# A change to a kernel

A Trainium2 kernel in raw Bass. Each change is traced through the code before it is run; then its result is given, and at the end why.

## The inputs

From the reference program:

~~~python
kernel_name = 'mk_adaln_ffn_d1_seqx_r2_61f93a'
_drawn_inputs = setup_inputs
def setup_inputs(seed: int=0):
    np.random.seed(seed)
    _w = jnp.asarray
    def _rec_inputs():
        import jax
        import jax.numpy as jnp
        _rk = jax.random.key(seed)
        x = -7.109e-05 + 0.9999 * jax.random.normal(jax.random.fold_in(_rk, 1), (8, 512, 2048), jnp.float32)
        _lenS = 512 - jax.random.randint(jax.random.fold_in(_rk, 7), (8,), 0, max(1, 512 // 4) + 1, jnp.int32)
        _lenS2 = 512 - jax.random.randint(jax.random.fold_in(_rk, 8), (8,), 0, max(1, 512 // 4) + 1, jnp.int32)
        itok_B_4_50 = jax.random.randint(jax.random.fold_in(_rk, 11), (8,), 4, 51, jnp.int32)
        return (x, itok_B_4_50)
    x, itok_B_4_50 = _rec_inputs()
    def _L0_cond_setup():
        import jax, jax.numpy as jnp
        import numpy as np
        RANK = 16
        ALPHA = 16.0
        SCALING = ALPHA / RANK
        key = jax.random.key(seed)
        k1, k2, k3, k4 = jax.random.split(key, 4)
        batch, n_tok, d_in, d_out, n_adapters, rank = (8, 1024, 2048, 2048, 64, RANK)
        x = jax.random.normal(k1, (batch, n_tok, d_in), dtype=jnp.float32)
        A = jax.random.normal(k2, (n_adapters, d_out, rank), dtype=jnp.float32) * 0.02
        B = jax.random.normal(k3, (n_adapters, rank, d_in), dtype=jnp.float32)
        adapter_ids = jax.random.randint(k4, (batch,), 0, n_adapters, dtype=jnp.int32)
        return {'x': x, 'A': A, 'B': B, 'adapter_ids': adapter_ids}
    _L0_cond_all = _L0_cond_setup()
    _L0_cond_in = {k: v for k, v in _L0_cond_all.items() if k in ('A', 'B')}
    del _L0_cond_all
    def _L0_ffn_setup():
        import jax, jax.numpy as jnp
        import numpy as np
        BATCH, TOK, DIM, OUT = (4, 1024, 2048, 2048)
        E, R, TOP_K = (8, 16, 2)
        SCALING = 16.0 / R
        key = jax.random.key(seed)
        ks = jax.random.split(key, 6)
        return {'x': jax.random.normal(ks[0], (BATCH, TOK, DIM), dtype=jnp.float32), 'W_base': jax.random.normal(ks[1], (OUT, DIM), dtype=jnp.float32) / np.sqrt(DIM), 'b_base': jax.random.normal(ks[2], (OUT,), dtype=jnp.float32) * 0.01, 'W_gate': jax.random.normal(ks[3], (E, DIM), dtype=jnp.float32) * 0.01, 'A': jax.random.normal(ks[4], (E, R, DIM), dtype=jnp.float32) / np.sqrt(DIM), 'B': jax.random.normal(ks[5], (OUT, OUT // OUT * R * 0 + R), dtype=jnp.float32)[None].repeat(E, 0) * 0.0 + jax.random.normal(ks[5], (E, OUT, R), dtype=jnp.float32) * 0.02}
    _L0_ffn_all = _L0_ffn_setup()
    _L0_ffn_in = {k: v for k, v in _L0_ffn_all.items() if k in ('W_base', 'b_base', 'W_gate', 'A', 'B')}
    del _L0_ffn_all
    return {'x': x, 'itok_B_4_50': itok_B_4_50, 'L0_cond_A': _L0_cond_in['A'], 'L0_cond_B': _L0_cond_in['B'], 'L0_ffn_W_base': _L0_ffn_in['W_base'], 'L0_ffn_b_base': _L0_ffn_in['b_base'], 'L0_ffn_W_gate': _L0_ffn_in['W_gate'], 'L0_ffn_A': _L0_ffn_in['A'], 'L0_ffn_B': _L0_ffn_in['B']}
def setup_inputs(seed=0):
    import zlib
    import numpy as np
    out = dict(_drawn_inputs(seed))
    spreads = {}
    factors = {'L0_ffn_b_base': 8.0}
    for name, (base, spread) in spreads.items():
        noise = np.random.default_rng([zlib.crc32(name.encode()), seed]).standard_normal(out[name].shape)
        drawn = base * np.exp(spread * noise) if base else spread * noise
        out[name] = jnp.asarray(drawn.astype(out[name].dtype))
    for name, factor in factors.items():
        out[name] = (out[name] * factor).astype(out[name].dtype)
    return out
~~~

## The kernel

This version passes the check below.

~~~python
from contextlib import ExitStack
import concourse.bass as bass
from concourse import mybir
F32 = mybir.dt.float32
BF16 = mybir.dt.bfloat16
I32 = mybir.dt.int32
ALU = mybir.AluOpType
ACT = mybir.ActivationFunctionType
AX_X = mybir.AxisListType.X
P = 128
BATCH, TOK, DIM = 8, 512, 2048
RANK = 16
EXPERTS = 8
CH = DIM // P
QUARTERS = 4
QW = DIM // QUARTERS
QC = CH // QUARTERS
STRIPS = 4
SUB = TOK // P
PARTS = 3
HOLD = RANK + EXPERTS
SPREAD = RANK + 2 * EXPERTS
TOP_K = 2
TIE = 2.0 ** -120
EG = EXPERTS * RANK + EXPERTS
QUAD = P // 4
PAIR = 2 * RANK
ROUNDS = BATCH // STRIPS
X_SLOTS = 12
B_SLOTS = 2
Z_SLOTS = 3
WARM_UP = 6
SP_GATHERS, ACT_GATHERS, POOL_GATHERS = (0, 1, 2), (3, 4, 5), (6, 7)
def place(b):
    return 2 * (b % STRIPS) + b // STRIPS
def quarters(b, *which):
    return [(b, q) for q in which]
def chunks(b, first, end):
    return [(b, c) for c in range(first, end)]
STORE_ORDER = (quarters(0, 0, 1, 2) + quarters(1, 0, 1, 2) + quarters(2, 0, 1) + quarters(0, 3) + quarters(1, 3)
               + quarters(2, 2, 3) + [(b, q) for b in range(3, BATCH) for q in range(QUARTERS)])
X_SLOT = {}
X_TURN = {}
for k in range(BATCH * QUARTERS):
    at = divmod(k, QUARTERS)
    X_SLOT[at] = k if k < X_SLOTS else X_SLOT[STORE_ORDER[k - X_SLOTS]]
    X_TURN[at] = 1 if k < X_SLOTS else X_TURN[STORE_ORDER[k - X_SLOTS]] + 1
OUT_ORDER = (chunks(0, 0, 12) + chunks(1, 0, 12) + chunks(2, 0, 8) + chunks(0, 12, 16) + chunks(1, 12, 16)
             + chunks(2, 8, 16) + [(b, c) for b in range(3, BATCH) for c in range(CH)])
OUT_BANK = ([0, 1, 2, 3, 4, 0, 1, 2, 4, 0, 1, 2]
            + [3, 0, 1, 2, 4, 0, 1, 2, 3, 4, 0, 1]
            + [2, 3, 0, 1, 2, 3, 0, 1] + [4, 5, 2, 3] + [0, 1, 4, 5]
            + [4, 5, 0, 1, 2, 3, 4, 5]
            + [0, 1, 2, 3, 4, 5, 0, 1, 2, 3, 4, 5, 0, 1, 2, 3]
            + [4, 5, 0, 1, 4, 5, 0, 1, 2, 3, 4, 5, 0, 1, 2, 3]
            + [(4 + n) % 6 for n in range((BATCH - 5) * CH)])
OUT_NUMBER = {at: n for n, at in enumerate(OUT_ORDER)}
OUT_BEFORE = [max([m for m in range(n) if OUT_BANK[m] == OUT_BANK[n]], default=None) for n in range(BATCH * CH)]
SETS = [(0, 0), (1, 0), (2, 0), (0, 1), (3, 0), (1, 1), (2, 1), (3, 1)]
def adaln_ffn_kernel(nc, xT, ids, A, B, WT, bias, EgT, BeT, fold, spread, block8, rank_desc, ident, out):
    with ExitStack() as ctx:
        def sb(name, shape, dt=F32):
            return ctx.enter_context(nc.sbuf_tensor(name, shape, dt))
        def ps(name):
            return ctx.enter_context(nc.psum_tensor(name, [P, TOK], F32))
        def sem(name):
            return ctx.enter_context(nc.semaphore(name))
        x_sb = sb("x_sb", [P, X_SLOTS, QC, TOK])
        m_sb = sb("m_sb", [P, ROUNDS, QUARTERS, STRIPS, QW])
        w_ring = m_sb[:, 1, :, :, :]
        early = m_sb[:, 0, 2:4, :, :].rearrange("p q s n -> p (q s n)")
        eg_sb = early[:, 0:CH * EG].rearrange("p (c n) -> p c n", c=CH)
        own_at = CH * EG
        ranks_sb = early[:, own_at:own_at + P]
        heads_sb = early[:, own_at + P:own_at + P + BATCH * SPREAD].rearrange("p (b h) -> p b h", b=BATCH)
        ht_at = own_at + P + BATCH * SPREAD
        ht_sb = early[:, ht_at:ht_at + P]
        block8_sb = early[:, ht_at + P:ht_at + 2 * P].rearrange("p (i r) -> p i r", r=RANK)
        desc_at = ht_at + 2 * P
        desc_raw = early[:, desc_at:desc_at + SUB * EXPERTS].rearrange("p (s e) -> p s e", s=SUB)
        lg_at = desc_at + (SUB + 2) * EXPERTS
        spread_sb = early[:, lg_at:lg_at + RANK]
        desc2 = early[:, desc_at + SUB * EXPERTS:desc_at + (SUB + 2) * EXPERTS].rearrange("p (k e) -> p k e", k=2)
        a_raw = m_sb[:, 0, 1, :, :].rearrange("p s n -> p (s n)").rearrange("p (b c r) -> p b c r", b=BATCH, c=CH)
        a_sb = sb("a_sb", [P, CH, BATCH, RANK])
        b_raw = sb("b_raw", [P, B_SLOTS, CH, RANK])
        b_sb = sb("b_sb", [P, B_SLOTS, CH, 2, RANK])
        be_sb = sb("be_sb", [P, DIM])
        g_sb = sb("g_sb", [P, QUARTERS, QW])
        bias_sb = sb("bias_sb", [P, CH])
        ids_sb = sb("ids_sb", [1, BATCH], I32)
        fold_raw = sb("fold_raw", [P, ROUNDS, P], BF16)
        fold_sb = sb("fold_sb", [P, ROUNDS, P])
        mask_sb = sb("mask_sb", [P, 2, RANK])
        hd_sb = sb("hd_sb", [P, BATCH, 2, RANK])
        head_sb = sb("head_sb", [P, BATCH, HOLD])
        desc_sb = sb("desc_sb", [P, STRIPS, EXPERTS])
        ident_sb = sb("ident_sb", [P, P])
        bx_sb = sb("bx_sb", [P, TOK])
        z_sb = sb("z_sb", [P, SUB, EXPERTS, RANK])
        zt_sb = sb("zt_sb", [P, Z_SLOTS, TOK])
        ties = sb("ties", [P, STRIPS, EXPERTS, EXPERTS])
        shift_sb = sb("shift_sb", [P, SUB, EXPERTS])
        exp_sb = sb("exp_sb", [P, SUB, EXPERTS])
        apart = sb("apart", [P, SUB, EXPERTS, EXPERTS])
        goes_first = apart
        ahead = sb("ahead", [P, SUB, EXPERTS, EXPERTS])
        rank_sb = sb("rank_sb", [P, SUB, EXPERTS])
        kept = sb("kept", [P, SUB, EXPERTS])
        route = sb("route", [P, SUB, EXPERTS])
        top = sb("top", [P, SUB])
        total = sb("total", [P, SUB])
        share = sb("share", [P, SUB])
        out_ps = [ps(f"out_ps{i}") for i in range(4)]
        g_ps = [ps(f"g_ps{i}") for i in range(2)]
        bx_ps = ps("bx_ps")
        tok_ps = ps("tok_ps")
        out_bank = out_ps + g_ps
        m_bank = [out_ps] * 4 + [g_ps + [tok_ps, bx_ps]] + [out_ps] * 3
        hl_ps = tok_ps[:, 0:EG]
        h_ps = bx_ps[:, 0:P]
        heads_ps = tok_ps[:, 0:BATCH * SPREAD]
        head_ps = heads_ps.rearrange("p (b h) -> p b h", b=BATCH)
        hold_ps = tok_ps[:, 0:SUB * HOLD].rearrange("p (s h) -> p s h", s=SUB)
        ids_loaded = sem("ids_loaded")
        a_loaded = sem("a_loaded")
        a_pooled = sem("a_pooled")
        be_loaded = sem("be_loaded")
        eg_loaded = sem("eg_loaded")
        consts_loaded = sem("consts_loaded")
        ident_loaded = sem("ident_loaded")
        b_loaded = [sem(f"b_loaded{i}") for i in range(B_SLOTS)]
        b_ready = sem("b_ready")
        a_dve = sem("a_dve")
        a_act = sem("a_act")
        w_loaded = [sem(f"w_loaded{i}") for i in range(QUARTERS)]
        x_loaded = [sem(f"x_loaded{i}") for i in range(X_SLOTS)]
        x_stored = [sem(f"x_stored{i}") for i in range(X_SLOTS)]
        w_used = sem("w_used")
        warm_ready = sem("warm_ready")
        desc_step = sem("desc_step")
        tables_ready = sem("tables_ready")
        own_ready = sem("own_ready")
        hl_done = sem("hl_done")
        ht_ready = sem("ht_ready")
        lg_ready = sem("lg_ready")
        h_done = sem("h_done")
        hd_ready = sem("hd_ready")
        head_done = sem("head_done")
        head_ready = sem("head_ready")
        g_ready = sem("g_ready")
        m_done = sem("m_done")
        m_ready = sem("m_ready")
        bx_done = sem("bx_done")
        bx_ready = sem("bx_ready")
        hold_done = sem("hold_done")
        step = sem("step")
        shifted = sem("shifted")
        exp_ready = sem("exp_ready")
        z_ready = sem("z_ready")
        zt_done = sem("zt_done")
        zt_ready = sem("zt_ready")
        out_done = sem("out_done")
        out_ready = sem("out_ready")
        N_CONSTS = 6
        block = ctx.enter_context(nc.Block())
        def gather_a(eng, b, loaded):
            index = eng.value_load(ids_sb[0:1, b:b + 1], min_val=0, max_val=A.shape[0] - 1)
            p = place(b)
            eng.dma_start(a_raw[:, p:p + 1, :, :], A[bass.ds(index, 1)].rearrange("a p c r -> p a c r")).then_inc(loaded, 16)
        def pack_a(s, copy):
            part = slice(s * QC, (s + 1) * QC)
            return copy(a_sb[:, part, :, :], a_raw[:, :, part, :].rearrange("p b c r -> p c b r"))
        def x_chunk(b, c):
            return x_sb[:, X_SLOT[b, c // QC], c % QC, :]
        @block.sync
        def _(sp):
            sp.dma_start(ids_sb[:, :], ids).then_inc(ids_loaded, 16)
            def load_w(q, s):
                if q > 0:
                    sp.wait_ge(w_used, (q - 1) * QUARTERS + s + 1)
                sp.dma_start(w_ring[:, s, :, :], WT[q, s]).then_inc(w_loaded[s], 16)
            load_w(0, 0)
            sp.wait_ge(ids_loaded, 16)
            for b in SP_GATHERS:
                gather_a(sp, b, a_loaded)
            for s in range(1, QUARTERS):
                load_w(0, s)
            def load_b(b):
                slot = b % B_SLOTS
                index = sp.value_load(ids_sb[0:1, b:b + 1], min_val=0, max_val=B.shape[0] - 1)
                if b >= B_SLOTS:
                    sp.wait_ge(b_ready, b - B_SLOTS + 1)
                sp.dma_start(b_raw[:, slot:slot + 1, :, :], B[bass.ds(index, 1)].rearrange("a p c r -> p a c r")).then_inc(b_loaded[slot], 16)
            def load_x(b, q):
                sp.dma_start(x_sb[:, X_SLOT[b, q], :, :], xT[b, q]).then_inc(x_loaded[X_SLOT[b, q]], 16)
            sp.dma_start(eg_sb, EgT).then_inc(eg_loaded, 16)
            load_w(1, 0)
            sp.dma_start(be_sb[:, :], BeT).then_inc(be_loaded, 16)
            load_w(1, 1)
            load_b(0)
            load_x(0, 0)
            load_w(1, 2)
            load_x(0, 1)
            load_w(1, 3)
            load_x(0, 2)
            load_w(2, 0)
            load_x(0, 3)
            load_w(2, 1)
            load_b(1)
            load_x(1, 0)
            load_w(2, 2)
            load_x(1, 1)
            load_w(2, 3)
            load_x(1, 2)
            load_x(1, 3)
            load_w(3, 0)
            load_b(2)
            load_x(2, 0)
            load_w(3, 1)
            load_x(2, 1)
            load_w(3, 2)
            load_x(2, 2)
            load_w(3, 3)
            load_x(2, 3)
            stores = [0] * X_SLOTS
            def store(b, q, pieces=(QC,)):
                slot = X_SLOT[b, q]
                c = 0
                for n in pieces:
                    sp.wait_ge(out_ready, OUT_NUMBER[b, q * QC + c + n - 1] + 1)
                    sp.dma_start(out[b, q, :, c:c + n, :], x_sb[:, slot, c:c + n, :]).then_inc(x_stored[slot], 16)
                    c += n
                    stores[slot] += 1
            def refill(k):
                slot = X_SLOT[STORE_ORDER[k]]
                b, q = divmod(k + X_SLOTS, QUARTERS)
                sp.wait_ge(x_stored[slot], 16 * X_TURN[STORE_ORDER[k]])
                if q == 0:
                    load_b(b)
                load_x(b, q)
            REFILLS = BATCH * QUARTERS - X_SLOTS
            for k, (b, q) in enumerate(STORE_ORDER):
                if k == BATCH * QUARTERS - 1:
                    store(b, q, (QC // 2,) + (1,) * (QC // 2))
                elif b >= BATCH - 2:
                    store(b, q, (QC // 2,) * 2)
                else:
                    store(b, q)
                if 0 < k <= REFILLS:
                    refill(k - 1)
            for slot in range(X_SLOTS):
                sp.wait_ge(x_stored[slot], 16 * stores[slot])
        @block.gpsimd
        def _(pool):
            pool.wait_ge(ids_loaded, 16)
            for b in POOL_GATHERS:
                gather_a(pool, b, a_pooled)
            pool.wait_ge(consts_loaded, 16 * N_CONSTS)
            pool.tensor_copy(fold_sb[:, :, :], fold_raw[:, :, :]).then_inc(tables_ready, 1)
            for k in range(2):
                pool.tensor_copy(desc2[:, k, :], desc_raw[:, 0, :]).then_inc(desc_step, 1)
            pool.wait_ge(desc_step, 2)
            doubled = desc2.rearrange("p k e -> p (k e)")
            for s in range(STRIPS):
                pool.tensor_copy(desc_sb[:, s, :], doubled[:, EXPERTS - 2 * s:2 * EXPERTS - 2 * s]).then_inc(desc_step, 1)
            for b in range(BATCH):
                slot = b % B_SLOTS
                pool.wait_ge(b_loaded[slot], 16 * (b // B_SLOTS + 1))
                if b >= B_SLOTS:
                    pool.wait_ge(bx_done, b - B_SLOTS + 1)
                pool.tensor_copy(b_sb[:, slot, :, :, :], b_raw[:, slot, :, :].unsqueeze(2).to_broadcast([P, CH, 2, RANK])).then_inc(b_ready, 1)
        @block.scalar
        def _(act):
            act.wait_ge(ids_loaded, 16)
            for b in ACT_GATHERS:
                gather_a(act, b, a_loaded)
            act.dma_start(ident_sb[:, :], ident).then_inc(ident_loaded, 16)
            act.dma_start(bias_sb[:, :], bias).then_inc(consts_loaded, 16)
            act.dma_start(fold_raw[0:PARTS * QUAD, :, :], fold).then_inc(consts_loaded, 16)
            act.dma_start(fold_raw[PARTS * QUAD:P, :, :], fold[0:QUAD]).then_inc(consts_loaded, 16)
            act.dma_start(block8_sb, block8).then_inc(consts_loaded, 16)
            act.dma_start(desc_raw, rank_desc).then_inc(consts_loaded, 16)
            act.dma_start(spread_sb, spread).then_inc(consts_loaded, 16)
            act.wait_ge(a_loaded, 16 * (BATCH - len(POOL_GATHERS)))
            act.wait_ge(a_pooled, 16 * len(POOL_GATHERS))
            for s in (1, 3):
                pack_a(s, lambda o, i: act.activation(o, i, ACT.Copy)).then_inc(a_act, 1)
            def copy_g(q):
                act.wait_ge(w_used, (q + 1) * QUARTERS)
                act.activation(g_sb[:, q, :], g_ps[q % 2][:, :], ACT.Copy).then_inc(g_ready, 1)
            def copy_m(q, g):
                n = SETS.index((q, g))
                act.wait_ge(m_done, n + 1)
                for s in range(STRIPS):
                    act.activation(m_sb[:, g, q, s, :], m_bank[n][s][:, :], ACT.Copy).then_inc(m_ready, 1)
            def copy_bx(b):
                act.wait_ge(bx_done, b + 1)
                if b > 0:
                    act.wait_ge(hold_done, b)
                act.activation(bx_sb[:, :], bx_ps[:, :], ACT.Copy).then_inc(bx_ready, 1)
            def exp(b):
                act.wait_ge(shifted, b + 1)
                act.activation(exp_sb[:, :, :], shift_sb[:, :, :], ACT.Exp).then_inc(exp_ready, 1)
            def copy_zt(b):
                act.wait_ge(zt_done, b + 1)
                act.activation(zt_sb[:, b % Z_SLOTS, :], bx_ps[:, :], ACT.Copy).then_inc(zt_ready, 1)
            copy_g(0)
            copy_m(0, 0)
            copy_g(1)
            copy_m(1, 0)
            copy_bx(0)
            exp(0)
            copy_g(2)
            copy_zt(0)
            copy_bx(1)
            copy_m(2, 0)
            exp(1)
            copy_zt(1)
            copy_bx(2)
            copy_m(0, 1)
            exp(2)
            copy_zt(2)
            copy_g(3)
            copy_m(3, 0)
            copy_bx(3)
            copy_m(1, 1)
            exp(3)
            copy_zt(3)
            copy_bx(4)
            copy_m(2, 1)
            exp(4)
            copy_zt(4)
            copy_bx(5)
            copy_m(3, 1)
            exp(5)
            copy_zt(5)
            for b in range(6, BATCH):
                copy_bx(b)
                exp(b)
                copy_zt(b)
        @block.vector
        def _(dve):
            for t in range(SUB):
                dve.memset(z_sb[:, t, :, :], 0.0).then_inc(warm_ready, 1)
            dve.wait_ge(a_loaded, 16 * (BATCH - len(POOL_GATHERS)))
            dve.wait_ge(a_pooled, 16 * len(POOL_GATHERS))
            for s in (0, 2):
                pack_a(s, dve.tensor_copy).then_inc(a_dve, 1)
            dve.wait_ge(consts_loaded, 16 * N_CONSTS)
            dve.tensor_scalar(ranks_sb.rearrange("p (k r) -> p k r", r=RANK), spread_sb.unsqueeze(1).to_broadcast([P, P // RANK, RANK]),
                              2.0, None, ALU.mult).then_inc(own_ready, 1)
            dve.tensor_tensor(heads_sb[:, :, 0:RANK], spread_sb.unsqueeze(1).to_broadcast([P, BATCH, RANK]), block8_sb, ALU.mult).then_inc(
                own_ready, 1)
            dve.tensor_reduce(mask_sb[:, :, :], block8_sb.rearrange("p (i e) r -> p e r i", e=2), AX_X, ALU.add).then_inc(
                tables_ready, 1)
            pairs = [P, STRIPS, EXPERTS, EXPERTS]
            dve.wait_ge(desc_step, 2 + STRIPS)
            dve.tensor_tensor(goes_first[:, :, :, :], desc_sb[:, :, :].unsqueeze(2).to_broadcast(pairs),
                              desc_sb[:, :, :].unsqueeze(3).to_broadcast(pairs), ALU.is_gt).then_inc(desc_step, 1)
            dve.wait_ge(desc_step, 3 + STRIPS)
            dve.tensor_scalar(ties[:, :, :, :], goes_first[:, :, :, :], -TIE, None, ALU.mult).then_inc(tables_ready, 1)
            dve.wait_ge(hl_done, 1)
            dve.tensor_copy(ht_sb, hl_ps[:, 0:P]).then_inc(ht_ready, 1)
            gates = [P, BATCH, EXPERTS]
            for k in range(2):
                at = RANK + k * EXPERTS
                dve.scalar_tensor_tensor(out=heads_sb[:, :, at:at + EXPERTS], in0=hl_ps[:, P:EG].unsqueeze(1).to_broadcast(gates), scalar=0.5,
                                         in1=block8_sb[:, :, 0:1].to_broadcast(gates), op0=ALU.mult, op1=ALU.mult).then_inc(lg_ready, 1)
            dve.wait_ge(h_done, 1)
            dve.wait_ge(tables_ready, 2)
            dve.tensor_tensor(hd_sb[:, :, :, :],
                              h_ps.rearrange("p (b r) -> p b r", b=BATCH).unsqueeze(2).to_broadcast([P, BATCH, 2, RANK]),
                              mask_sb[:, :, :].unsqueeze(1).to_broadcast([P, BATCH, 2, RANK]), ALU.mult).then_inc(hd_ready, 1)
            dve.wait_ge(head_done, 1)
            dve.tensor_copy(head_sb[:, :, 0:RANK], head_ps[:, :, 0:RANK]).then_inc(head_ready, 1)
            turned = RANK + EXPERTS
            stride = ROUNDS * SPREAD - 2
            by_strip = tok_ps[:, turned:turned + STRIPS * stride].rearrange("p (s k) -> p s k", s=STRIPS)
            head_by_strip = head_sb[:, :, :].rearrange("p (s g) h -> p s g h", g=ROUNDS)
            for g in range(ROUNDS):
                at = g * SPREAD
                dve.tensor_copy(head_by_strip[:, :, g, RANK:HOLD], by_strip[:, :, at:at + EXPERTS]).then_inc(head_ready, 1)
            def wide(x):
                return x.unsqueeze(2).to_broadcast([P, SUB, EXPERTS])
            N_STEPS = 8
            def routing(b):
                count = [0]
                def then(ins):
                    count[0] += 1
                    ins.then_inc(step, 1)
                    dve.wait_ge(step, b * N_STEPS + count[0])
                dve.wait_ge(hold_done, b + 1)
                logits = hold_ps[:, :, RANK:HOLD]
                square = [P, SUB, EXPERTS, EXPERTS]
                then(dve.tensor_reduce(top[:, :], logits, AX_X, ALU.max))
                dve.tensor_tensor(shift_sb[:, :, :], logits, wide(top[:, :]), ALU.subtract).then_inc(shifted, 1)
                dve.wait_ge(shifted, b + 1)
                then(dve.tensor_tensor(apart[:, :, :, :], shift_sb[:, :, :].unsqueeze(2).to_broadcast(square),
                                       shift_sb[:, :, :].unsqueeze(3).to_broadcast(square), ALU.subtract))
                then(dve.tensor_tensor(ahead[:, :, :, :], apart[:, :, :, :],
                                       ties[:, b % STRIPS, :, :].unsqueeze(1).to_broadcast(square), ALU.is_gt))
                then(dve.tensor_reduce(rank_sb[:, :, :], ahead[:, :, :, :], AX_X, ALU.add))
                dve.wait_ge(exp_ready, b + 1)
                then(dve.scalar_tensor_tensor(out=kept[:, :, :], in0=rank_sb[:, :, :], scalar=float(TOP_K), in1=exp_sb[:, :, :],
                                              op0=ALU.is_lt, op1=ALU.mult))
                then(dve.tensor_reduce(total[:, :], kept[:, :, :], AX_X, ALU.add))
                then(dve.reciprocal(share[:, :], total[:, :]))
                then(dve.tensor_tensor(route[:, :, :], kept[:, :, :], wide(share[:, :]), ALU.mult))
                assert count[0] == N_STEPS
                if b > 0:
                    dve.wait_ge(zt_done, b)
                for t in range(SUB):
                    dve.tensor_tensor(z_sb[:, t, :, :],
                                      hold_ps[:, t, 0:RANK].unsqueeze(1).to_broadcast([P, EXPERTS, RANK]),
                                      route[:, t, :].unsqueeze(2).to_broadcast([P, EXPERTS, RANK]), ALU.mult).then_inc(z_ready, 1)
            def finish(b, first, end):
                for c in range(first, end):
                    n = OUT_NUMBER[b, c]
                    dve.wait_ge(out_done, n + 1)
                    x = x_chunk(b, c)
                    dve.scalar_tensor_tensor(out=x, in0=out_bank[OUT_BANK[n]][:, :], scalar=bias_sb[:, c:c + 1], in1=x,
                                             op0=ALU.add, op1=ALU.add).then_inc(out_ready, 1)
            dve.wait_ge(tables_ready, 3)
            routing(0)
            finish(0, 0, 8)
            routing(1)
            finish(0, 8, 12)
            finish(1, 0, 4)
            routing(2)
            finish(1, 4, 12)
            finish(2, 0, 8)
            finish(0, 12, 16)
            finish(1, 12, 16)
            routing(3)
            finish(2, 8, 16)
            for b in range(3, BATCH - 1):
                first = 4 if b < 5 else 5
                finish(b, 0, first)
                routing(b + 1)
                finish(b, first, CH)
            finish(BATCH - 1, 0, CH)
        @block.tensor
        def _(pe):
            pe.wait_ge(warm_ready, SUB)
            warm = z_sb[:, :, :, :].rearrange("p t e r -> p (t e r)")
            for n in range(WARM_UP):
                pe.matmul(out_ps[0][:, :], warm[:, 0:P], warm, start=True, stop=True)
            def multiply_w(q, s):
                if q >= 2 and s == 0:
                    pe.wait_ge(g_ready, q - 1)
                pe.wait_ge(w_loaded[s], 16 * (q + 1))
                if q == 0:
                    pe.wait_ge(a_act if s % 2 else a_dve, s // 2 + 1)
                for i in range(QC):
                    c = s * QC + i
                    mm = pe.matmul(g_ps[q % 2][:, :], a_sb[:, c, :, :].rearrange("p b r -> p (b r)"), w_ring[:, s, i, :], start=(c == 0), stop=(c == CH - 1))
                mm.then_inc(w_used, 1)
            def multiply_m(q, g):
                n = SETS.index((q, g))
                pe.wait_ge(g_ready, q + 1)
                part = slice(q * QW, (q + 1) * QW)
                for s in range(STRIPS):
                    rows = slice(s * QUAD, (s + 1) * QUAD)
                    pe.matmul(m_bank[n][s][:, :], fold_sb[rows, g, :], g_sb[rows, q, :], start=True, stop=False)
                for s in range(STRIPS):
                    for i in range(STRIPS):
                        rows = slice(i * QUAD, (i + 1) * QUAD)
                        j = (i + s) % STRIPS
                        mm = pe.matmul(m_bank[n][s][j * QUAD:(j + 1) * QUAD, :],
                                       hd_sb[rows, ROUNDS * s + g, :, :].rearrange("p e r -> p (e r)"), be_sb[rows, part],
                                       start=False, stop=True)
                mm.then_inc(m_done, 1)
            def multiply_b(b):
                for q in range(QUARTERS):
                    pe.wait_ge(x_loaded[X_SLOT[b, q]], 16 * X_TURN[b, q])
                pe.wait_ge(b_ready, b + 1)
                if b > 0:
                    pe.wait_ge(zt_ready, b)
                for c in range(CH):
                    j = c % STRIPS
                    pair = b_sb[:, b % B_SLOTS, c, :, :].rearrange("p k r -> p (k r)")
                    mm = pe.matmul(bx_ps[QUAD * j:QUAD * (j + 1), :], pair, x_chunk(b, c), start=(c < STRIPS), stop=(c >= CH - STRIPS))
                mm.then_inc(bx_done, 1)
            def multiply_head(b):
                pe.wait_ge(bx_ready, b + 1)
                if b > 0:
                    pe.wait_ge(z_ready, SUB * b)
                for t in range(SUB):
                    mm = pe.matmul(hold_ps[:, t, :], bx_sb[:, t * P:(t + 1) * P], head_sb[:, place(b), :], start=True, stop=True)
                mm.then_inc(hold_done, 1)
            def turn_z(b):
                for t in range(SUB):
                    pe.wait_ge(z_ready, b * SUB + t + 1)
                    mm = pe.transpose(bx_ps[:, t * P:(t + 1) * P], z_sb[:, t, :, :].rearrange("p e r -> p (e r)"), ident_sb[:, :])
                mm.then_inc(zt_done, 1)
            def outputs_left(b, c):
                pe.wait_ge(out_ready, OUT_NUMBER[b, c] + 1)
            def set_copied(q, g, strips=STRIPS):
                pe.wait_ge(m_ready, STRIPS * SETS.index((q, g)) + strips)
            def multiply_out(b, first, end):
                for c in range(first, end):
                    n = OUT_NUMBER[b, c]
                    if c == 0:
                        pe.wait_ge(zt_ready, b + 1)
                    if OUT_BEFORE[n] is not None:
                        pe.wait_ge(out_ready, OUT_BEFORE[n] + 1)
                    pe.matmul(out_bank[OUT_BANK[n]][:, :], m_sb[:, b // STRIPS, c // QC, b % STRIPS, (c % QC) * P:(c % QC + 1) * P],
                              zt_sb[:, b % Z_SLOTS, :], start=True, stop=True).then_inc(out_done, 1)
            def multiply_out_behind(q, g, b, first):
                for k in range(STRIPS):
                    assert OUT_BANK[OUT_NUMBER[b, first + k]] == k
                    set_copied(q, g, k + 1)
                    multiply_out(b, first + k, first + k + 1)
            for s in range(QUARTERS):
                multiply_w(0, s)
            multiply_w(1, 0)
            pe.wait_ge(eg_loaded, 16)
            for c in range(CH):
                mm = pe.matmul(hl_ps, a_sb[:, c, :, :].rearrange("p b r -> p (b r)"), eg_sb[:, c, :], start=(c == 0), stop=(c == CH - 1))
            mm.then_inc(hl_done, 1)
            multiply_w(1, 1)
            pe.wait_ge(ht_ready, 1)
            pe.wait_ge(ident_loaded, 16)
            pe.transpose(h_ps, ht_sb, ident_sb[:, :]).then_inc(h_done, 1)
            pe.wait_ge(own_ready, 2)
            pe.wait_ge(lg_ready, 2)
            pe.matmul(heads_ps, ranks_sb, heads_sb.rearrange("p b h -> p (b h)"), start=True, stop=True).then_inc(head_done, 1)
            multiply_w(1, 2)
            pe.wait_ge(be_loaded, 16)
            pe.wait_ge(hd_ready, 1)
            multiply_m(0, 0)
            multiply_w(1, 3)
            multiply_w(2, 0)
            set_copied(0, 0)
            multiply_m(1, 0)
            multiply_w(2, 1)
            multiply_b(0)
            multiply_w(2, 2)
            pe.wait_ge(head_ready, 1 + ROUNDS)
            multiply_head(0)
            multiply_w(2, 3)
            turn_z(0)
            multiply_w(3, 0)
            set_copied(1, 0)
            multiply_out(0, 0, 4)
            pe.wait_ge(g_ready, 3)
            multiply_out(0, 4, 8)
            multiply_b(1)
            outputs_left(0, 7)
            multiply_m(2, 0)
            multiply_head(1)
            multiply_w(3, 1)
            set_copied(2, 0)
            multiply_out(0, 8, 12)
            turn_z(1)
            multiply_w(3, 2)
            multiply_out(1, 0, 4)
            multiply_b(2)
            outputs_left(1, 3)
            multiply_m(0, 1)
            multiply_head(2)
            multiply_out(1, 4, 5)
            multiply_out_behind(0, 1, 1, 5)
            multiply_out(1, 9, 12)
            turn_z(2)
            multiply_w(3, 3)
            multiply_out(2, 0, 4)
            outputs_left(1, 9)
            pe.wait_ge(z_ready, 3 * SUB)
            pe.wait_ge(zt_ready, 3)
            multiply_m(3, 0)
            multiply_out(2, 4, 8)
            set_copied(3, 0)
            multiply_out(0, 12, 16)
            multiply_out(1, 12, 16)
            multiply_b(3)
            outputs_left(1, 13)
            multiply_m(1, 1)
            multiply_head(3)
            multiply_out(2, 8, 10)
            multiply_out_behind(1, 1, 2, 10)
            turn_z(3)
            multiply_out(2, 14, 16)
            for b in (3, 4):
                multiply_out(b, 0, 4)
                multiply_b(b + 1)
                outputs_left(b, 3)
                multiply_m(b - 1, 1)
                multiply_head(b + 1)
                multiply_out(b, 4, 6)
                multiply_out_behind(b - 1, 1, b, 6)
                multiply_out(b, 10, 13)
                turn_z(b + 1)
                multiply_out(b, 13, 16)
            for b in range(5, BATCH - 1):
                multiply_out(b, 0, 4)
                multiply_b(b + 1)
                multiply_out(b, 4, 5)
                multiply_head(b + 1)
                multiply_out(b, 5, 13)
                turn_z(b + 1)
                multiply_out(b, 13, 16)
            multiply_out(BATCH - 1, 0, CH)
def kernel(x, itok_B_4_50, L0_cond_A, L0_cond_B, L0_ffn_W_base, L0_ffn_b_base, L0_ffn_W_gate, L0_ffn_A, L0_ffn_B):
    import ml_dtypes
    import numpy as np
    import concourse.bacc as bacc
    from concourse.bass_utils import run_bass_kernel_spmd
    def lay(a):
        return np.ascontiguousarray(a)
    x, W = np.asarray(x), np.asarray(L0_ffn_W_base)
    eye, rank_eye = np.eye(P, dtype=np.float32), np.eye(RANK, dtype=np.float32)
    arrays = {
        "xT": lay(x.reshape(BATCH, TOK, QUARTERS, QC, P).transpose(0, 2, 4, 3, 1)),
        "ids": lay(np.asarray(itok_B_4_50).reshape(1, BATCH)),
        "A": lay(np.asarray(L0_cond_A).reshape(-1, P, CH, RANK)),
        "B": lay(np.asarray(L0_cond_B).reshape(-1, RANK, CH, P).transpose(0, 3, 2, 1)),
        "WT": lay(W.reshape(QUARTERS, QW, P, QUARTERS, QC).transpose(0, 3, 2, 4, 1)),
        "bias": lay(np.asarray(L0_ffn_b_base).reshape(CH, P).T),
        "EgT": lay(np.concatenate([np.asarray(L0_ffn_A).reshape(EXPERTS * RANK, P, CH),
                                   np.asarray(L0_ffn_W_gate).reshape(EXPERTS, P, CH)]).transpose(1, 2, 0)),
        "BeT": lay(np.asarray(L0_ffn_B).transpose(0, 2, 1).reshape(EXPERTS * RANK, DIM)),
        "fold": lay(np.tile(np.eye(QUAD, dtype=np.float32).reshape(QUAD, ROUNDS, 1, RANK), (PARTS, 1, EXPERTS, 1)).reshape(
            PARTS * QUAD, ROUNDS, P).astype(ml_dtypes.bfloat16)),
        "spread": lay(np.tile(rank_eye * 0.5, (BATCH, 1))),
        "block8": lay(np.kron(np.eye(EXPERTS, dtype=np.float32), np.ones((RANK, RANK), np.float32)).reshape(P, EXPERTS, RANK)),
        "rank_desc": lay(np.broadcast_to(np.arange(EXPERTS, 0, -1, dtype=np.float32), (P, SUB, EXPERTS))),
        "ident": eye,
    }
    nc = bacc.Bacc("TRN2", target_bir_lowering=False, num_devices=1)
    args = [nc.dram_tensor(name, a.shape, mybir.dt.from_np(a.dtype), kind="ExternalInput").ap()
            for name, a in arrays.items()]
    out = nc.dram_tensor("out", (BATCH, QUARTERS, P, QC, TOK), F32, kind="ExternalOutput").ap()
    adaln_ffn_kernel(nc, *args, out)
    r = run_bass_kernel_spmd(nc, [arrays], core_ids=[0])
    got = r.results[0]["out"].reshape(BATCH, QUARTERS, P, QC, TOK)
    return lay(got.transpose(0, 4, 1, 3, 2).reshape(BATCH, TOK, DIM))
~~~

## The check

Each version is built for the chip and then run in the instruction-level simulator with its race detector on. The run must end, and the outputs must be finite and agree with the reference within bounds. A version can fail by a data race, a semaphore race, a deadlock, NaN or inf, wrong values, a read of memory that it has not written, or a refusal by the build. The simulator fills memory that was never written with NaN and refuses most reads of bytes that still belong to an earlier tile.

## Change 1, to the kernel above

~~~diff
--- before.py
+++ after.py
@@ -29,7 +29,8 @@
 X_SLOTS = 12
 B_SLOTS = 2
 Z_SLOTS = 3
-WARM_UP = 6
+SP_STORES = 4
+WARM_UP = 9
 SP_GATHERS, ACT_GATHERS, POOL_GATHERS = (0, 1, 2), (3, 4, 5), (6, 7)
 def place(b):
     return 2 * (b % STRIPS) + b // STRIPS
@@ -86,6 +87,7 @@
         b_raw = sb("b_raw", [P, B_SLOTS, CH, RANK])
         b_sb = sb("b_sb", [P, B_SLOTS, CH, 2, RANK])
         be_sb = sb("be_sb", [P, DIM])
+        warm_act = sb("warm_act", [P, 1])
         g_sb = sb("g_sb", [P, QUARTERS, QW])
         bias_sb = sb("bias_sb", [P, CH])
         ids_sb = sb("ids_sb", [1, BATCH], I32)
@@ -124,6 +126,7 @@
         hold_ps = tok_ps[:, 0:SUB * HOLD].rearrange("p (s h) -> p s h", s=SUB)
         ids_loaded = sem("ids_loaded")
         a_loaded = sem("a_loaded")
+        a_first = sem("a_first")
         a_pooled = sem("a_pooled")
         be_loaded = sem("be_loaded")
         eg_loaded = sem("eg_loaded")
@@ -136,6 +139,7 @@
         w_loaded = [sem(f"w_loaded{i}") for i in range(QUARTERS)]
         x_loaded = [sem(f"x_loaded{i}") for i in range(X_SLOTS)]
         x_stored = [sem(f"x_stored{i}") for i in range(X_SLOTS)]
+        last_stored = sem("last_stored")
         w_used = sem("w_used")
         warm_ready = sem("warm_ready")
         desc_step = sem("desc_step")
@@ -164,12 +168,15 @@
         out_ready = sem("out_ready")
         N_CONSTS = 6
         block = ctx.enter_context(nc.Block())
-        def gather_a(eng, b, loaded):
-            index = eng.value_load(ids_sb[0:1, b:b + 1], min_val=0, max_val=A.shape[0] - 1)
+        def load_ids(eng, batches):
+            _, values = nc.values_load_multi_w_load_instructions(ids_sb[0:1, batches[0]:batches[-1] + 1], engines=[eng.engine],
+                                                                 min_val=0, max_val=A.shape[0] - 1)
+            return zip(batches, values)
+        def gather_a(eng, b, index, loaded):
             p = place(b)
             eng.dma_start(a_raw[:, p:p + 1, :, :], A[bass.ds(index, 1)].rearrange("a p c r -> p a c r")).then_inc(loaded, 16)
-        def pack_a(s, copy):
-            part = slice(s * QC, (s + 1) * QC)
+        def pack_a(first, end, copy):
+            part = slice(first, end)
             return copy(a_sb[:, part, :, :], a_raw[:, :, part, :].rearrange("p b c r -> p c b r"))
         def x_chunk(b, c):
             return x_sb[:, X_SLOT[b, c // QC], c % QC, :]
@@ -182,8 +189,9 @@
                 sp.dma_start(w_ring[:, s, :, :], WT[q, s]).then_inc(w_loaded[s], 16)
             load_w(0, 0)
             sp.wait_ge(ids_loaded, 16)
-            for b in SP_GATHERS:
-                gather_a(sp, b, a_loaded)
+            for b, index in load_ids(sp, SP_GATHERS):
+                gather_a(sp, b, index, a_first if b == SP_GATHERS[0] else a_loaded)
+            sp.wait_ge(a_first, 16)
             for s in range(1, QUARTERS):
                 load_w(0, s)
             def load_b(b):
@@ -223,15 +231,6 @@
             load_x(2, 2)
             load_w(3, 3)
             load_x(2, 3)
-            stores = [0] * X_SLOTS
-            def store(b, q, pieces=(QC,)):
-                slot = X_SLOT[b, q]
-                c = 0
-                for n in pieces:
-                    sp.wait_ge(out_ready, OUT_NUMBER[b, q * QC + c + n - 1] + 1)
-                    sp.dma_start(out[b, q, :, c:c + n, :], x_sb[:, slot, c:c + n, :]).then_inc(x_stored[slot], 16)
-                    c += n
-                    stores[slot] += 1
             def refill(k):
                 slot = X_SLOT[STORE_ORDER[k]]
                 b, q = divmod(k + X_SLOTS, QUARTERS)
@@ -240,22 +239,23 @@
                     load_b(b)
                 load_x(b, q)
             REFILLS = BATCH * QUARTERS - X_SLOTS
-            for k, (b, q) in enumerate(STORE_ORDER):
-                if k == BATCH * QUARTERS - 1:
-                    store(b, q, (QC // 2,) + (1,) * (QC // 2))
-                elif b >= BATCH - 2:
-                    store(b, q, (QC // 2,) * 2)
-                else:
-                    store(b, q)
-                if 0 < k <= REFILLS:
-                    refill(k - 1)
-            for slot in range(X_SLOTS):
-                sp.wait_ge(x_stored[slot], 16 * stores[slot])
+            for k in range(REFILLS):
+                refill(k)
+            pieces = 0
+            for k, (b, q) in enumerate(STORE_ORDER[-SP_STORES:]):
+                last = k == SP_STORES - 1
+                c = 0
+                for n in (QC // 2,) + (1,) * (QC // 2) if last else (QC // 2,) * 2:
+                    sp.wait_ge(out_ready, OUT_NUMBER[b, q * QC + c + n - 1] + 1)
+                    sp.dma_start(out[b, q, :, c:c + n, :], x_sb[:, X_SLOT[b, q], c:c + n, :]).then_inc(last_stored, 16)
+                    c += n
+                    pieces += 1
+            sp.wait_ge(last_stored, 16 * pieces)
         @block.gpsimd
         def _(pool):
             pool.wait_ge(ids_loaded, 16)
-            for b in POOL_GATHERS:
-                gather_a(pool, b, a_pooled)
+            for b, index in load_ids(pool, POOL_GATHERS):
+                gather_a(pool, b, index, a_pooled)
             pool.wait_ge(consts_loaded, 16 * N_CONSTS)
             pool.tensor_copy(fold_sb[:, :, :], fold_raw[:, :, :]).then_inc(tables_ready, 1)
             for k in range(2):
@@ -264,28 +264,43 @@
             doubled = desc2.rearrange("p k e -> p (k e)")
             for s in range(STRIPS):
                 pool.tensor_copy(desc_sb[:, s, :], doubled[:, EXPERTS - 2 * s:2 * EXPERTS - 2 * s]).then_inc(desc_step, 1)
-            for b in range(BATCH):
+            def double_b(b):
                 slot = b % B_SLOTS
                 pool.wait_ge(b_loaded[slot], 16 * (b // B_SLOTS + 1))
                 if b >= B_SLOTS:
                     pool.wait_ge(bx_done, b - B_SLOTS + 1)
                 pool.tensor_copy(b_sb[:, slot, :, :, :], b_raw[:, slot, :, :].unsqueeze(2).to_broadcast([P, CH, 2, RANK])).then_inc(b_ready, 1)
+            for b in range(B_SLOTS + 1):
+                double_b(b)
+            stores = [0] * X_SLOTS
+            for k, (b, q) in enumerate(STORE_ORDER[:-SP_STORES]):
+                if k % QUARTERS == 0 and B_SLOTS < k // QUARTERS + 2 < BATCH:
+                    double_b(k // QUARTERS + 2)
+                slot = X_SLOT[b, q]
+                pool.wait_ge(out_ready, OUT_NUMBER[b, (q + 1) * QC - 1] + 1)
+                pool.dma_start(out[b, q], x_sb[:, slot, :, :]).then_inc(x_stored[slot], 16)
+                stores[slot] += 1
+            for slot in range(X_SLOTS):
+                pool.wait_ge(x_stored[slot], 16 * stores[slot])
         @block.scalar
         def _(act):
             act.wait_ge(ids_loaded, 16)
-            for b in ACT_GATHERS:
-                gather_a(act, b, a_loaded)
+            for b, index in load_ids(act, ACT_GATHERS):
+                gather_a(act, b, index, a_loaded)
+            act.wait_ge(warm_ready, 1)
+            act.activation(warm_act[:, :], z_sb[:, 0, 0, 0:1], ACT.Copy)
+            act.wait_ge(a_first, 16)
+            act.wait_ge(a_loaded, 16 * (BATCH - len(POOL_GATHERS) - 1))
+            act.wait_ge(a_pooled, 16 * len(POOL_GATHERS))
+            for s in (1, 3):
+                pack_a(s * QC, (s + 1) * QC, lambda o, i: act.activation(o, i, ACT.Copy)).then_inc(a_act, 1)
+            act.dma_start(spread_sb, spread).then_inc(consts_loaded, 16)
+            act.dma_start(block8_sb, block8).then_inc(consts_loaded, 16)
             act.dma_start(ident_sb[:, :], ident).then_inc(ident_loaded, 16)
-            act.dma_start(bias_sb[:, :], bias).then_inc(consts_loaded, 16)
+            act.dma_start(desc_raw, rank_desc).then_inc(consts_loaded, 16)
             act.dma_start(fold_raw[0:PARTS * QUAD, :, :], fold).then_inc(consts_loaded, 16)
             act.dma_start(fold_raw[PARTS * QUAD:P, :, :], fold[0:QUAD]).then_inc(consts_loaded, 16)
-            act.dma_start(block8_sb, block8).then_inc(consts_loaded, 16)
-            act.dma_start(desc_raw, rank_desc).then_inc(consts_loaded, 16)
-            act.dma_start(spread_sb, spread).then_inc(consts_loaded, 16)
-            act.wait_ge(a_loaded, 16 * (BATCH - len(POOL_GATHERS)))
-            act.wait_ge(a_pooled, 16 * len(POOL_GATHERS))
-            for s in (1, 3):
-                pack_a(s, lambda o, i: act.activation(o, i, ACT.Copy)).then_inc(a_act, 1)
+            act.dma_start(bias_sb[:, :], bias).then_inc(consts_loaded, 16)
             def copy_g(q):
                 act.wait_ge(w_used, (q + 1) * QUARTERS)
                 act.activation(g_sb[:, q, :], g_ps[q % 2][:, :], ACT.Copy).then_inc(g_ready, 1)
@@ -343,10 +358,12 @@
         def _(dve):
             for t in range(SUB):
                 dve.memset(z_sb[:, t, :, :], 0.0).then_inc(warm_ready, 1)
-            dve.wait_ge(a_loaded, 16 * (BATCH - len(POOL_GATHERS)))
+            dve.wait_ge(a_first, 16)
+            dve.wait_ge(a_loaded, 16 * (BATCH - len(POOL_GATHERS) - 1))
             dve.wait_ge(a_pooled, 16 * len(POOL_GATHERS))
-            for s in (0, 2):
-                pack_a(s, dve.tensor_copy).then_inc(a_dve, 1)
+            pack_a(0, 1, dve.tensor_copy).then_inc(a_dve, 1)
+            pack_a(1, QC, dve.tensor_copy).then_inc(a_dve, 1)
+            pack_a(2 * QC, 3 * QC, dve.tensor_copy).then_inc(a_dve, 1)
             dve.wait_ge(consts_loaded, 16 * N_CONSTS)
             dve.tensor_scalar(ranks_sb.rearrange("p (k r) -> p k r", r=RANK), spread_sb.unsqueeze(1).to_broadcast([P, P // RANK, RANK]),
                               2.0, None, ALU.mult).then_inc(own_ready, 1)
@@ -450,10 +467,14 @@
                 if q >= 2 and s == 0:
                     pe.wait_ge(g_ready, q - 1)
                 pe.wait_ge(w_loaded[s], 16 * (q + 1))
-                if q == 0:
-                    pe.wait_ge(a_act if s % 2 else a_dve, s // 2 + 1)
+                if q == 0 and s % 2:
+                    pe.wait_ge(a_act, s // 2 + 1)
+                elif q == 0:
+                    pe.wait_ge(a_dve, 3 if s else 1)
                 for i in range(QC):
                     c = s * QC + i
+                    if q == 0 and c == 1:
+                        pe.wait_ge(a_dve, 2)
                     mm = pe.matmul(g_ps[q % 2][:, :], a_sb[:, c, :, :].rearrange("p b r -> p (b r)"), w_ring[:, s, i, :], start=(c == 0), stop=(c == CH - 1))
                 mm.then_inc(w_used, 1)
             def multiply_m(q, g):
~~~

### Trace

1. Hunks in order.
 - Constants: `SP_STORES = 4`, `WARM_UP` 6 to 9 (writes `out_ps[0]`, reads `z_sb`).
 - New buffer `warm_act` [P,1]; new semaphores `a_first`, `last_stored`.
 - `load_ids` replaces per-batch `value_load` for the A gathers; `gather_a` takes the index; `pack_a` takes a chunk range.
 - SP: the first gather signals `a_first`, then SP waits for it. All stores but the last four leave SP, and 20 refills run in a row. The last four stores signal `last_stored`.
 - Pool: `double_b(0..2)`, then 28 stores interleaved with `double_b(3..7)`, then final `x_stored` waits.
 - ACT: a warm activation, packs before constant DMAs, DMAs reordered.
 - DVE: three packs of `a_sb`, with split waits.
 - PE: new `a_dve` thresholds in `multiply_w`.

2. Is there space for `warm_act`? Bytes per partition: `x_sb` 98304, `m_sb` 65536, `a_sb` 8192, `b_raw` 2048, `b_sb` 4096, `be_sb` 8192, `g_sb` 8192, `bias_sb` 64, `ids_sb` 32, `fold_raw` 512, `fold_sb` 1024, `mask_sb` 128, `hd_sb` 1024, `head_sb` 768, `desc_sb` 128, `ident_sb` 512, `bx_sb` 2048, `z_sb` 2048, `zt_sb` 6144, `ties` 1024, `shift_sb` and `exp_sb` 256, `apart` and `ahead` 2048, rank/kept/route 384, top/total/share 48. The sum is 212752. The Trainium skill's SBUF page gives about 208 KiB usable, 212992. Adding 4 gives 212756. Even with 32-byte rounding of the four small tiles, the total is 212832, which stays within about 208 KiB.

3. Do nine warm-up matmuls disturb anything? They write `out_ps[0]` only, after `pe.wait_ge(warm_ready, SUB)`. The first later writer of that bank is `multiply_m(0, 0)` on the same engine, with `start=True`. The first DVE overwrite of `z_sb` is in `routing(0)`, behind `hold_done`, a later PE instruction. Closed.

4. `load_ids`: the batches (0,1,2), (3,4,5), (6,7) are contiguous, so the slices `0:3`, `3:6`, `6:8` give 3, 3 and 2 values, matching the zip. `ids_sb` is written by the SP DMA, and each engine waits `ids_loaded` 16 first. The indices 4..50 lie inside 0..63. Up to three index values are held at once on an engine. The helper's body is not printed; nothing in the lines contradicts its call form.

5. Gather counts. `a_first` receives 16 from b=0. `a_loaded` receives b=1,2 from SP and b=3,4,5 from ACT, 80 in all. The waits ask 16*(8-2-1)=80, and `a_pooled` asks 32. Every threshold is the full total, so no partial DMA mix can meet one. Both packing engines also wait `a_first`. SP's `a_first` wait depends only on its own issued DMA.

6. Packs against PE. DVE writes chunk 0 (count 1), chunks 1..3 (count 2) and chunks 8..11 (count 3). ACT writes 4..7 (1) and 12..15 (2). PE: s=0 waits `a_dve` 1, and at c=1 waits 2; s=1 waits `a_act` 1; s=2 waits `3 if s else 1`, so 3; s=3 waits `a_act` 2. Each chunk is covered before its read. The one-chunk pack has shapes [P,1,8,16] on both sides. `a_raw` is overwritten by `copy_m(1, 0)` on ACT, after PE has consumed `a_dve` 3 and signalled through `w_used` and `m_done`. That holds.

7. Is the warm activation legal and ordered? It reads `z_sb[:, 0, 0, 0:1]`, [P,1], written by the first memset, behind `warm_ready` 1. Only DVE increments that semaphore, and its queue is strict FIFO, so count 1 means t=0. `warm_act` has no reader. The later overwrite `z_sb[:, 0, :, :]` in `routing(0)` follows `exp_ready` 1, from a later ACT instruction on a FIFO queue. The read is finished.

8. Constant DMAs. `consts_loaded` gets spread, block8, desc, fold, fold head and bias: six, equal to `N_CONSTS`. `ident` has its own semaphore and PE waits for it. Could moving them behind the packs form a cycle? ACT waits for gathers; Pool issues its gathers before waiting for constants; SP does not wait for constants. PE can finish W quarter 0 without them. No cycle. `bias_sb` is last, and DVE waits for all 96 before any `finish`. The `early` region is not overwritten by `copy_m(2, 0)` until PE work that depends on these constants.

9. Moved stores: does a refill still wait for the right one? Trip k=0: Pool waits `out_ready` for (0,3), stores (0,0) and signals `x_stored[0]`; `refill(0)` waits 16, then runs `load_b(3)` and `load_x(3, 0)`. Trip k=12: store (3,0), whose slot is 0 with turn 2; `refill(12)` waits 32 and loads (6,0). Could another increment meet that wait? The next store into a slot needs `out_ready`, which needs `x_loaded`, which needs that refill, itself issued after the wait. Each slot thus has one store in flight per turn, and 16 per turn is the full increment. Last trip k=19: store (4,3) frees (7,3).

10. Could Pool and SP block each other over B? `double_b(2)` waits `bx_done` 1 and `b_loaded[0]` 32. `load_b(2)` is issued in SP's initial list after `b_ready` 1. `multiply_b(0)` needs only batch 0 loads and `b_ready` 1, so this proceeds.
 `double_b(3)` comes at k=4 (4//4+2=3): it needs `load_b(3)` from refill 0, freed by store 0, and `bx_done` 2. `multiply_b(3)` needs refills 0..3, hence stores 0..3, all before it in Pool's list. It does not need store 4.
 Stores 0..3 are (0,0),(0,1),(0,2),(1,0), whose outputs (to `multiply_out(1, 0, 4)`) precede `multiply_b(3)` in PE order.

11. Middle and last trips of that chain. `double_b(4)` at k=8 needs refill 4 and `bx_done` 3. `multiply_b(4)` needs stores 4..7: (1,1),(1,2),(2,0),(2,1), all computed before `multiply_out(3, 0, 4)`. `double_b(5)` at k=12 needs refill 8; stores 8..11 are (0,3),(1,3),(2,2),(2,3), finished before batch 4 begins. `double_b(6)` at k=16 and `double_b(7)` at k=20 need stores 12 and 16 and `bx_done` 5 and 6. `multiply_b(6)` follows `multiply_out(5, 0, 4)`, when batch 3 is complete; `multiply_b(7)` needs batch 4's stores. At k=24 the condition `8 < BATCH` is false. All eight doublings occur once, in order, so `b_ready` b+1 keeps its meaning.

12. B buffer reuse: `load_b(4)` waits `b_ready` 3, so `double_b(2)` has read slot 0. `double_b(4)` waits `bx_done` 3, so PE has read slot 0's pair for batch 2. `b_loaded[0]` cannot reach 48 before 32 was consumed.

13. The tail. SP stores (7,0..3): 2+2+2+3 pieces = 9, waiting 144 on `last_stored`. Widths 2+2 and 2+1+1 each cover four chunks. Each waits `out_ready` for its last chunk, incremented in DVE order. Pool covers the other 28 stores, and 28+4=32 quarters. Pool then waits each slot's own total, which includes each slot's last Pool store; slots reused for batch 7 were waited on by refills 16..19. All outputs land before the end.

14. Operands: a plain fp32 SBUF to DRAM copy from Pool is an ordinary SWDGE DMA; no PSUM is touched. The Trainium skill's SBUF page says descriptor writing can stall behind VectorE in 2-port modes, which costs time, not correctness.

15. Weighing: no fault was found. The riskiest new access is the SP refill of an `x_sb` slot whose store is now issued by Pool; `sp.wait_ge(x_stored[slot], 16 * X_TURN[STORE_ORDER[k]])` closes it. What remains is the unprinted index helper and the tight SBUF total. The forecast is a pass.

Verdict before the run: it passes the check (chance of passing: 90 in 100).

### Result

The version passed the check.

## Why change 1 passed

A near version failed with a semaphore race:

~~~text
SemaphoreRace: SP (I-99) waits for semaphore $101 a_loaded >= 32, which can be met by Activation (I-483) (incremented it to 16), SP (I-87) (incremented it to 32) and also by Activation (I-493) (incremented it to 80), SP (I-97) (incremented it to 96): on hardware the wait may pass after either.
~~~

From that version to this one:

~~~diff
--- before.py
+++ after.py
@@ -127,4 +127,5 @@
         ids_loaded = sem("ids_loaded")
         a_loaded = sem("a_loaded")
+        a_first = sem("a_first")
         a_pooled = sem("a_pooled")
         be_loaded = sem("be_loaded")
@@ -190,6 +191,6 @@
             sp.wait_ge(ids_loaded, 16)
             for b, index in load_ids(sp, SP_GATHERS):
-                gather_a(sp, b, index, a_loaded)
-            sp.wait_ge(a_loaded, 16 * 2)
+                gather_a(sp, b, index, a_first if b == SP_GATHERS[0] else a_loaded)
+            sp.wait_ge(a_first, 16)
             for s in range(1, QUARTERS):
                 load_w(0, s)
@@ -289,5 +290,6 @@
             act.wait_ge(warm_ready, 1)
             act.activation(warm_act[:, :], z_sb[:, 0, 0, 0:1], ACT.Copy)
-            act.wait_ge(a_loaded, 16 * (BATCH - len(POOL_GATHERS)))
+            act.wait_ge(a_first, 16)
+            act.wait_ge(a_loaded, 16 * (BATCH - len(POOL_GATHERS) - 1))
             act.wait_ge(a_pooled, 16 * len(POOL_GATHERS))
             for s in (1, 3):
@@ -357,5 +359,6 @@
             for t in range(SUB):
                 dve.memset(z_sb[:, t, :, :], 0.0).then_inc(warm_ready, 1)
-            dve.wait_ge(a_loaded, 16 * (BATCH - len(POOL_GATHERS)))
+            dve.wait_ge(a_first, 16)
+            dve.wait_ge(a_loaded, 16 * (BATCH - len(POOL_GATHERS) - 1))
             dve.wait_ge(a_pooled, 16 * len(POOL_GATHERS))
             pack_a(0, 1, dve.tensor_copy).then_inc(a_dve, 1)
~~~

The easiest place to break was SP's new wait for its first A gather before `load_w(0, s)` for s = 1 to 3. Here `gather_a` gives batch 0 its own semaphore, and `sp.wait_ge(a_first, 16)` asks for that semaphore's whole and only increment.

The near version sent all six SP and ACT gathers to `a_loaded` and waited for `16 * 2`. That is a partial count of 96, with two engines incrementing. The message shows it: the wait by I-99 for 32 can be met by Activation's increment to 16 and SP's to 32, and also by Activation's to 80 and SP's to 96. The rule comes from the message: a wait is a race when it can also be met by an increment that it did not count and that is ordered neither after the wait nor after the increments that it counted. The Trainium skill's DMA page gives the hardware side, since completions of DMAs sharing a semaphore mix and only a full count shows landed data.

Moving one gather out leaves five on `a_loaded`. Both packing engines therefore wait for `a_first` 16, for 80 on `a_loaded`, which is `16 * (BATCH - len(POOL_GATHERS) - 1)`, and for 32 on `a_pooled`. All are full totals.

The moved stores keep `sp.wait_ge(x_stored[slot], 16 * X_TURN[STORE_ORDER[k]])` before each refill, with one store per slot in flight. The SP tail waits for 144, the total of nine pieces. A chip run of either version is not run.

The trace in hindsight. The forecast was right. Step 5 decided it, counting `a_first` at 16, `a_loaded` at 80 and `a_pooled` at 32, each wait asking the full total. Step 9 closed the refills after the stores moved to Pool. The recount agrees: 212752 bytes before `warm_act`, 20 refills, 28 Pool stores, nine SP pieces, and `double_b(3)` to `double_b(7)` at k = 4, 8, 12, 16 and 20. Step 4 rested on the unprinted body of `values_load_multi_w_load_instructions`, and step 2 on an assumed rounding; the pass settles that the build accepts both.

To carry over. When a change adds an early wait for one DMA of a group that two engines signal on one semaphore, with nothing ordering the other increments after that wait or after those it counts, check that this DMA has its own semaphore and that each remaining wait asks the full total of what is left.
